# A change to a kernel

A Trainium2 kernel in raw Bass. Each change is traced through the code before it is run; then its result is given, and at the end why.

## The inputs

The reference program's inputs, by name, type and shape:

~~~text
L0_attn_x: float32 [32, 512, 256]
L0_attn_Wq: float32 [256, 256]
L0_attn_bq: float32 [256]
L0_attn_Wk: float32 [256, 256]
L0_attn_bk: float32 [256]
L0_attn_Wv: float32 [256, 256]
L0_attn_bv: float32 [256]
L0_attn_Wo: float32 [256, 256]
L0_attn_bo: float32 [256]
L0_ffn_ln_gamma: float32 [256]
L0_ffn_ln_beta: float32 [256]
L0_ffn_fc1_q: int32 [256, 1024]
L0_ffn_fc1_scales: float32 [2, 1024]
L0_ffn_fc1_bias: float32 [1024]
L0_ffn_fc2_q: int32 [1024, 256]
L0_ffn_fc2_scales: float32 [8, 256]
L0_ffn_fc2_bias: float32 [256]
~~~

## The kernel

This version passes the check below. Parts that the changes do not touch are left out, as marked.

~~~python
from contextlib import ExitStack
import concourse.bass as bass
from concourse import mybir
import numpy as np
F32 = mybir.dt.float32
F32R = mybir.dt.float32r
I32 = mybir.dt.int32
ALU = mybir.AluOpType
ACT = mybir.ActivationFunctionType
P = 128
EPS = 1e-5
class Event:
    def __init__(self, sem, per, step=1, early=0):
        self.sem, self.per, self.step, self.early = sem, per, step, early
    def done(self, instruction):
        return instruction.then_inc(self.sem, self.step)
    def value(self, batch, k):
        return (batch + self.early) * (self.per * self.step) + (k + 1) * self.step
class Waiter:
    def __init__(self, engine, i):
        self.engine, self.i, self.known = engine, i, {}
# ... lines 22 to 24 left out
    def need(self, event, shift=0, k=None):
        k = event.per - 1 if k is None else k
        if self.known.get((id(event), shift), -1) >= k:
            return
        self.known[(id(event), shift)] = k
        value = event.value(self.i + shift, k)
        if not isinstance(value, int) or value > 0:
            self.engine.wait_ge(event.sem, value)
def build(nc, x, wq_t, bq, wk_t, bk, wv_t, bv, wo_t, bo, gamma, beta, q1, sc1, b1, q2, sc2, b2, out):
    B, S, D = x.shape
    F = q1.shape[1]
    HEADS = 16
    HD = D // HEADS
    C = S // P
    T = D // P
    HT = HEADS // T
# ... lines 41 to 46 stand in the diff
    assert D == 2 * P and S == 4 * P and HD == 16 and G1 == T and G2 == FT
    x_v = x.rearrange("b (c p) d -> b p c d", p=P)
    out_v = out.rearrange("b (c p) d -> b p c d", p=P)
    with ExitStack() as ctx:
        def sb(name, shape, dtype=F32):
            return ctx.enter_context(nc.sbuf_tensor(name, shape, dtype))
        def bank(name):
            return ctx.enter_context(nc.psum_tensor(name, [P, 512], F32))
        def sem(name):
            return ctx.enter_context(nc.semaphore(name))
        w_hi = {n: sb(f"w{n}_hi", [P, T, D], F32R) for n in "qkvo"}
        w_lo = {n: sb(f"w{n}_lo", [P, T, D], F32R) for n in "qkvo"}
        w1_q = sb("w1_q", [P, T, F], F32R)
        w2_hi, w2_lo = sb("w2_hi", [P, FT, D], F32R), sb("w2_lo", [P, FT, D], F32R)
# ... lines 61 to 67 stand in the diff
        minus_half = sb("minus_half", [P, C])
        bias_qk = sb("bias_qk", [P, 2, T])
        bias_qkm = sb("bias_qkm", [P, 2, T])
        bias_qk1 = sb("bias_qk1", [P, 2, T])
        scale_1 = sb("scale_1", [P, T, FT])
        bias_1 = sb("bias_1", [P, FT])
        beta_w1 = sb("beta_w1", [P, T, FT])
        bias_1in = sb("bias_1in", [P, FT])
        gamma_c, beta_c, bv_c = sb("gamma_c", [P, T]), sb("beta_c", [P, T]), sb("bv_c", [P, T])
        bias_o = sb("bias_o", [P, D])
        bias_2 = sb("bias_2", [P, D])
        x_in = sb("x_in", [P, C, D])
        xb = sb("xb", [P, C, D])
        x_hat = sb("x_hat", [P, C, D])
        xt_hi, xt_lo = sb("xt_hi", [P, T, S], F32R), sb("xt_lo", [P, T, S], F32R)
# ... lines 83 to 100 stand in the diff
        ve1, rstd1 = sb("ve1", [P, C]), sb("rstd1", [P, C])
        tiny = sb("tiny", [P, 6, C])
        stage_qkvo = {n: t for n, t in zip("qkvo", (phi_q, phi_k, k_tok, x1))}
        half_w2 = [P, FT // 2, D]
# ... lines 105 to 107 left out
        w1_i = [staged(probs[t][:, :, :]) for t in range(T)]
        w2_i = [v_pad[:, 2 * n:2 * n + 2, :, :, :].rearrange("p c r a x -> p (c r a x)").rearrange("p (g n) -> p g n", n=D)
                for n in range(2)]
        sc2_b = [staged(silu_f[:, 2 * n:2 * n + 2, :], half_w2) for n in range(2)]
        w2_f = [hn2, res]
        num = [bank(f"num{t}") for t in range(T)]
        state_acc = bank("state_acc")
        sc = [bank(f"sc{r}") for r in range(2)]
        ring = [bank(f"ring{n}") for n in range(3)]
        USES = ["v1", "ht0", "ht1", "f1a", "f1b", "f2a", "f2b", "f3a", "rb0", "f3b", "rb1", "f4a", "f4b",
                "f5a", "f5b", "f6a", "f6b", "f7a", "f7b", "xt0", "xt1", "k0", "q0", "z0", "z1", "wo0", "wo1"]
        NEXT_USES = {"xt0", "xt1", "k0", "q0"}
# ... lines 120 to 126 stand in the diff
            return state_acc[:, n:n + HT]
        def ring_bank(use):
            return BORROWED[use] if use in BORROWED else ring[USES.index(use) % 3]
        def ev(name, per, **more):
            return Event(sem(name), per, **more)
        load = ev("load", 1, step=16)
        ln1_st = ev("ln1_st", 1)
        ln1_mv = ev("ln1_mv", 1)
        ln1_ve = ev("ln1_ve", 1)
        ln1_r = ev("ln1_r", 1)
        xhat = ev("xhat", 1)
        e_xb = ev("e_xb", 1)
        xt_pe, xt_h, xt_l = ev("xt_pe", T), ev("xt_h", T), ev("xt_l", T)
        qk_pe, qk_exp, qk_clip, phi = ev("qk_pe", 2 * T), ev("qk_exp", 2 * T), ev("qk_clip", 2 * T), ev("phi", 2 * T)
        v_pe, v_sb = ev("v_pe", C // 2), ev("v_sb", C)
# ... lines 142 to 147 stand in the diff
        masked = [ev(f"masked{r}", len(VE_MASKS[r])) for r in range(2)]
        copied, po_masked = ev("copied", len(POOL_MASKS)), ev("po_masked", len(POOL_MASKS))
        def need_masked(w, u, r):
            if u in VE_MASKS[r]:
                w.need(masked[r], 0, VE_MASKS[r].index(u))
            else:
                w.need(po_masked, 0, POOL_MASKS.index(u))
        upd_pe, snap = ev("upd_pe", C - 1), ev("snap", C - 1)
        av_pe = ev("av_pe", U)
        den_pe, rden, rspread, rb_pe, rb_sb = ev("den_pe", 1), ev("rden", 1), ev("rspread", 1), ev("rb_pe", T), ev("rb_sb", T)
        attn, at_h, at_l = ev("attn", T), ev("at_h", T), ev("at_l", T)
        wo_pe, e_x1 = ev("wo_pe", C // 2), ev("e_x1", C // 2)
        ln2_v = ev("ln2_v", 7)
        ln2_p = ev("ln2_p", 2)
        e_hn2 = ev("e_hn2", C)
        F_ = dict(early=1)
        e_hn, res_a, e_res = ev("e_hn", 1, **F_), ev("res_a", 1, **F_), ev("e_res", 1, **F_)
        ht_pe, ht_h, ht_l = ev("ht_pe", T, **F_), ev("ht_h", T, **F_), ev("ht_l", T, **F_)
        f_pe = ev("f_pe", T * FT, **F_)
        f_a, f_b = ev("f_a", FT, **F_), ev("f_b", FT, **F_)
        silu, sh, sl = ev("silu", FT, **F_), ev("sh", FT, **F_), ev("sl", FT, **F_)
        z_pe, e_out = ev("z_pe", C // 2, **F_), ev("e_out", C // 2, **F_)
        store = ev("store", 2, step=16, **F_)
        Waiter.idle = sem("idle")
        p_const, p_bias, p_dma = sem("p_const"), sem("p_bias"), sem("p_dma")
        p_wdma = {n: sem(f"p_wdma_{n}") for n in ("k", "q", "v", "o", "1", "2")}
        p_split_a, p_split_v, p_v, p_pe = sem("p_split_a"), sem("p_split_v"), sem("p_v"), sem("p_pe")
        LAST_READ = {
            "v1": (v_sb, 3), "ht0": (ht_l, 0), "ht1": (ht_l, 1), "rb0": (rb_sb, 0),
            "rb1": (rb_sb, 1), "z0": (e_out, 0), "z1": (e_out, 1), "wo0": (e_x1, 0), "wo1": (e_x1, 1),
            "xt0": (xt_l, 0), "xt1": (xt_l, 1), "k0": (phi, 0), "q0": (phi, 1),
        } | {f"f{j}{ab}": ((f_a, f_b)["ab".index(ab)], j) for j in range(FT) for ab in "ab"}
        def batch_shift(use):
            return -1 if use in FFN_USES else 1 if use in NEXT_USES else 0
        def free_bank(w, use, present):
            if use == "v0":
# ... lines 184 to 193 stand in the diff
            while True:
                earlier = m < 0
                other = USES[m % len(USES)]
                shift = batch_shift(other) - earlier
                exists = other in present or (earlier and not (isinstance(w.i, int) and w.i + shift >= B))
                if USES.index(other) % 3 == USES.index(use) % 3 and exists:
# ... lines 200 to 203 left out
        def pe_split3(e, target, pairs):
            n = 0
            for (lh, ll), (rh, rl) in pairs:
                for a, b in ((lh, rh), (lh, rl), (ll, rh)):
                    last = e.matmul(target, a, b, start=(n == 0), stop=(n == 3 * len(pairs) - 1))
                    n += 1
# ... lines 210 to 216 stand in the diff
            last = pe_split3(e, qk_bank("kq".index(n), m)[:, :], [
                ((w_hi[n][:, t, cols], w_lo[n][:, t, cols]), (xt_hi[:, t, :], xt_lo[:, t, :])) for t in range(T)])
            qk_pe.done(last)
        def pe_tokens(e, w, n, lhs, use, present, event):
            free_bank(w, use, present)
            for h in range(2):
                toks = slice((2 * int(use[-1]) + h) * P, (2 * int(use[-1]) + h + 1) * P)
                last = pe_split3(e, ring_bank(use)[:, h * D:(h + 1) * D], [
                    ((lhs[0][:, t, toks], lhs[1][:, t, toks]), (w_hi[n][:, t, :], w_lo[n][:, t, :])) for t in range(T)])
            event.done(last)
        def pe_transposes(e, w, src, t, use, present, event, chunk_ready=None):
            free_bank(w, use, present)
            for c in range(C):
                if chunk_ready:
                    chunk_ready(c)
                last = e.transpose(ring_bank(use)[:, c * P:(c + 1) * P], src[:, c, t * P:(t + 1) * P], ident[:, :])
            event.done(last)
        def pe_iteration(e, i, A, Fn, N):
            w = Waiter(e, i)
            present = {u for u in USES if (Fn if u in FFN_USES else N if u in NEXT_USES else A)}
# ... lines 237 to 243 left out
            def fc1(j):
# ... lines 245 to 248 left out
                for t in range(T):
                    use = f"f{j}{'ab'[t]}"
                    free_bank(w, use, present)
                    e.matmul(ring_bank(use)[:, :], w1_q[:, t, cols], gt_hi[:, t, :], start=True, stop=False)
                    f_pe.done(e.matmul(ring_bank(use)[:, :], w1_q[:, t, cols], gt_lo[:, t, :], start=False, stop=True))
            def fc2(c):
                if not Fn:
                    return
                w.need(sh, -1)
                w.need(sl, -1)
                n, h = divmod(c, 2)
                if h == 0:
                    free_bank(w, f"z{n}", present)
                toks = slice(c * P, (c + 1) * P)
                last = pe_split3(e, ring_bank(f"z{n}")[:, h * D:(h + 1) * D], [
                    ((s_hi[:, j, toks], s_lo[:, j, toks]), (w2_hi[:, j, :], w2_lo[:, j, :])) for j in range(FT)])
                if h:
                    z_pe.done(last)
            def k_transposes(n):
                w.need(phi, 0, 2)
                free_bank(w, f"kt{n}", present)
                for h in range(2):
                    for t in range(T):
                        c = 2 * n + h
                        last = e.transpose(ring_bank(f"kt{n}")[:, (h * T + t) * P:(h * T + t + 1) * P],
                                           phi_k[:, t, c * P:(c + 1) * P], ident[:, :])
# ... lines 275 to 297 stand in the diff
                if c:
                    w.need(snap, 0, c - 1)
                    e.matmul(num[t][:, c * P:(c + 1) * P], state[:, (c - 1) % 2, t, :], phi_q[:, t, c * P:(c + 1) * P],
                             start=False, stop=False, skip_group_check=True)
            def update_state(c):
# ... lines 303 to 307 left out
                for t in range(T):
                    last = e.matmul(state_acc[:, t * P:(t + 1) * P], k_tok[:, c, t * P:(t + 1) * P],
                                    v_pad[:, c, t * HT // 2:(t + 1) * HT // 2, 0:4:3, :],
                                    start=False, stop=True, skip_group_check=True)
                upd_pe.done(last)
            def values(u):
                c, t = divmod(u, T)
                for r in range(2):
                    need_masked(w, u, r)
                w.need(v_sb, 0, c)
                if c == 0:
                    w.need(phi, 0)
# ... lines 320 to 344 left out
            def project_kq(m):
                if N:
                    w.need(xt_l, 1)
                    pe_projection(e, w, "k", m, 1, present)
                    pe_projection(e, w, "q", m, 1, present)
# ... lines 350 to 362 left out
            if A:
# ... lines 364 to 367 left out
            if A:
                scores(1)
                values(0)
            for u in range(2, U):
                if u < 7:
                    fc1(u + 1)
                if A and 2 <= u < 2 + T:
                    spread_reciprocals(u - 2)
                if A:
# ... lines 377 to 379 left out
                if u == 6 and N:
                    x_transposes()
                if A:
# ... lines 383 to 398 stand in the diff
            return probs[u % 2][:, r * HV:(r + 1) * HV, :]
        def mask_half(e, w, u, r):
            w.need(sc_pe, 0, u)
            if u >= 2:
                w.need(av_pe, 0, u - 2)
            else:
                w.need(av_pe, -1)
            masked[r].done(e.tensor_tensor(
                half_probs(u, r), sc[r][:, :].rearrange("p (h q) -> p h q", h=HV),
                causal[:, None, :].to_broadcast([P, HV, P]), ALU.mult))
        def ve_norm_x(e, w, s):
# ... lines 410 to 418 left out
            ln1_ve.done(e.tensor_scalar(ve1[:, :], mv1[:, :, 1], EPS, None, ALU.add))
        def ve_x_hat(e, w, s, c):
            w.need(ln1_r, s)
            w.need(xt_pe, s - 1)
            last = e.tensor_scalar(x_hat[:, c, :], x_in[:, c, :], mv1[:, c, 0:1], rstd1[:, c:c + 1],
                                   ALU.subtract, ALU.mult)
            if c == C - 1:
                xhat.done(last)
        def ve_lo(e, w, bank_, hi, lo, t, hi_event, shift, event):
            w.need(hi_event, shift, t)
            event.done(e.tensor_tensor(lo[:, t, :], bank_, hi[:, t, :].bitcast(F32), ALU.subtract))
        def ve_iteration(e, i, A, Fn, N, preparation=(None, None, None)):
            w = Waiter(e, i)
            def features(n, s):
                m, is_q = n // 2, n % 2
                w.need(qk_exp, s, n)
                w.need(av_pe, s - 1, U - T + m)
                dst = phi_q if is_q else phi_k
                phi.done(e.scalar_tensor_tensor(
                    out=dst[:, m, :], in0=qk_bank(is_q, m)[:, :], scalar=bias_qk1[:, 1 - is_q, m:m + 1],
                    in1=clip[:, n % 2, :], op0=ALU.add, op1=ALU.max))
            def next_features(n):
                if N:
# ... lines 442 to 458 stand in the diff
                w.need(f_a, -1, j)
                w.need(f_pe, -1, T * j + 1)
                slot = silu_f[:, j % SLOTS, :]
                f_b.done(e.scalar_tensor_tensor(out=slot, in0=ring_bank(f"f{j}b")[:, :], scalar=scale_1[:, 1, j:j + 1],
                                                in1=slot, op0=ALU.mult, op1=ALU.add))
            def mask(u):
                for r in range(1 if u in POOL_MASKS else 2):
                    mask_half(e, w, u, r)
            def snapshot(c):
                w.need(upd_pe, 0, c)
                if c >= 2:
                    w.need(av_pe, 0, T * c - 1)
                else:
                    w.need(av_pe, -1)
                snap.done(e.tensor_tensor(state[:, c % 2, :, :], state_acc[:, 0:T * P].rearrange("p (t f) -> p t f", t=T),
                                          head_ones[:, None, :].to_broadcast([P, T, P]), ALU.mult))
            def reciprocals():
                w.need(den_pe, 0)
                rden.done(e.reciprocal(rden_tok[:, :, :, :], state_acc[:, DEN].rearrange("p (t c h) -> p t c h", t=T, c=C)))
            def final(n):
                w.need(z_pe, -1, n)
                w.need(e_res, -1)
                cs = slice(2 * n, 2 * n + 2)
                e_out.done(e.scalar_tensor_tensor(
                    out=res[:, cs, :], in0=ring_bank(f"z{n}")[:, :].rearrange("p (c d) -> p c d", c=2), scalar=0.5,
                    in1=res[:, cs, :], op0=ALU.mult, op1=ALU.add))
            if Fn:
                for t in range(T):
                    w.need(ht_h, -1, t)
# ... lines 488 to 495 stand in the diff
                mask(0)
                snapshot(0)
                reciprocals()
            if N:
# ... lines 500 to 503 left out
            if A:
                mask(1)
            for u in range(2, U):
                if u < 7:
                    ffn_sum(u + 1)
                if A:
# ... lines 510 to 512 left out
                if N and 2 <= u < 2 + C:
                    ve_x_hat(e, w, 1, u - 2)
                if Fn and 2 <= u < 2 + C:
                    c = u - 2
                    w.need(store, -2)
                    last = e.tensor_scalar(res[:, c, :], x1[:, c, :], mv2[:, c, 0:1], tiny[:, 1, c:c + 1],
                                           ALU.subtract, ALU.mult)
                    if c == C - 1:
                        e_hn.done(last)
                if N and u == 6:
                    for t in range(T):
                        ve_lo(e, w, ring_bank(f"xt{t}")[:, :], xt_hi, xt_lo, t, xt_h, 1, xt_l)
# ... lines 525 to 548 stand in the diff
                for n in range(2):
                    w.need(wo_pe, 0, n)
                    cs = slice(2 * n, 2 * n + 2)
                    e_x1.done(e.tensor_tensor(x1[:, cs, :], ring_bank(f"wo{n}")[:, :].rearrange("p (c d) -> p c d", c=2),
                                              xb[:, cs, :], ALU.add))
# ... lines 554 to 557 left out
                w.alone(ln2_v, 0, 0)
                for c in range(C):
                    last = e.bn_aggr(mv2[:, c, :], stats2[:, c, :])
# ... lines 561 to 574 stand in the diff
                w.need(ht_pe, -1)
# ... lines 576 to 588 stand in the diff
                w.need(pe_event, shift, t)
                event.done(e.activation(hi[:, t, :], ring_bank(use)[:, :], ACT.Copy))
            def ffn_scaled(j):
                if not Fn:
                    return
# ... lines 594 to 599 stand in the diff
                                      bias=bias_1[:, j:j + 1], scale=scale_1[:, 0, j:j + 1]))
            def ffn_silu(j):
                if not Fn:
                    return
                slot = silu_f[:, j % SLOTS, :]
                w.need(f_b, -1, j)
                silu.done(e.activation(slot, slot, ACT.Silu))
                w.need(silu, -1, j)
# ... lines 608 to 622 stand in the diff
                    w.need(qk_pe, s, n)
                    if n >= 2:
                        w.need(phi, s, n - 2)
                    else:
                        w.need(phi, s - 1)
                    part = clip[:, n % 2, :]
                    qk_clip.done(e.activation(part, qk_bank(is_q, m)[:, :], ACT.Relu,
                                              bias=bias_qkm[:, 1 - is_q, m:m + 1], scale=-1.0))
                    w.need(qk_clip, s, n)
                    qk_exp.done(e.activation(part, part, ACT.Exp, scale=-1.0))
            if Fn:
                for t in range(T):
                    w.need(wo_pe, -1)
                    w.need(ht_pe, -1, t)
                    ht_h.done(e.activation(gt_hi[:, t, :], ring_bank(f"ht{t}")[:, :], ACT.Copy,
                                           scale=gamma_c[:, t:t + 1]))
            if A:
                for c in range(C):
                    w.need(v_pe, 0, c // 2)
                    if c == 0:
                        w.need(av_pe, -1)
                    h = c % 2
                    v_sb.done(e.activation(
                        v_pad[:, c, :, 0:4:3, :],
                        ring_bank(f"v{c // 2}")[:, h * D:(h + 1) * D].rearrange("p (r a x) -> p r a x", a=2, x=HD),
                        ACT.Copy))
            if A:
                for n in range(2):
                    w.need(kt_pe, 0, n)
                    w.need(upd_pe, -1)
                    kt_sb.done(e.activation(k_tok[:, 2 * n:2 * n + 2, :],
                                            ring_bank(f"kt{n}")[:, :].rearrange("p (c d) -> p c d", c=2), ACT.Copy))
# ... lines 655 to 658 left out
            if A:
                w.need(rden, 0)
                rspread.done(e.activation(qk[:, :, :].rearrange("p t (c h x) -> p (t c h) x", c=C, x=HD),
                                          rden_tok[:, :, :, :].rearrange("p t c h -> p (t c h)")[:, :, None]
                                          .to_broadcast([P, U * HT, HD]), ACT.Copy))
            ffn_silu(1)
# ... lines 665 to 672 stand in the diff
                    w.need(av_pe, 0, u - 2)
                    copied.done(e.activation(half_probs(u, 1), sc[1][:, :].rearrange("p (h q) -> p h q", h=HV), ACT.Copy))
            for j in range(3, FT - 1):
# ... lines 676 to 680 left out
            copy_scores(FT - 2)
            ffn_scaled(FT - 1)
            if N:
# ... lines 684 to 686 left out
            ffn_silu(FT - 2)
            ffn_silu(FT - 1)
            if N:
                e.activation(table_warm[:, 0:1], ones[:, 0:1], ACT.Exp)
                exponentials(0, 1)
            def attention_hi(t):
# ... lines 693 to 706 stand in the diff
        def po_norm(e, w, s):
            w.need(ln1_ve, s)
            w.need(xhat, s - 1)
            ln1_r.done(e.tensor_tensor(rstd1[:, :], ve1[:, :], minus_half[:, :], ALU.pow))
        def po_xb(e, w, s):
            w.need(load, s)
            w.need(e_x1, s - 1)
            if isinstance(w.i, int) and w.i < 0:
                e.wait_ge(p_v, V_W2)
                e.memset(v_pad[:, :, :, :, :], 0.0).then_inc(p_const, 1)
                e.wait_ge(p_v, V_BIAS_O)
            e_xb.done(e.tensor_tensor(xb[:, :, :], x_in[:, :, :], bias_o[:, None, :].to_broadcast([P, C, D]), ALU.add))
        def po_iteration(e, i, A, Fn, N):
            w = Waiter(e, i)
            def ffn_lo(j):
# ... lines 722 to 725 left out
                sl.done(e.tensor_tensor(s_lo[:, j, :], silu_f[:, j % SLOTS, :], s_hi[:, j, :].bitcast(F32), ALU.subtract))
            if N:
# ... lines 728 to 730 left out
            for j in range(2, FT):
                if A and j in POOL_MASKS:
                    w.need(copied, 0, POOL_MASKS.index(j))
                    po_masked.done(e.tensor_tensor(half_probs(j, 1), half_probs(j, 1),
                                                   causal[:, None, :].to_broadcast([P, HV, P]), ALU.mult))
                ffn_lo(j)
            if Fn:
                w.need(e_hn, -1)
                res_a.done(e.tensor_tensor(res[:, :, :], x1[:, :, :], res[:, :, :], ALU.add))
                w.need(res_a, -1)
# ... lines 741 to 751 stand in the diff
                w.need(ln2_v, 0, 5)
                ln2_p.done(e.tensor_tensor(tiny[:, 4, :], tiny[:, 3, :], minus_half[:, :], ALU.pow))
            if N:
                for t in range(T):
# ... lines 756 to 768 stand in the diff
                    cs = slice(2 * n, 2 * n + 2)
                    store.done(e.dma_start(out_v[i - 1][:, cs, :], res[:, cs, :]))
                if N2 and n == 0:
                    sp_load(e, w, 2, i + 2)
# ... lines 773 to 778 left out
        def early(e, *events):
            for v in events:
                e.sem_inc(v.sem, v.per * v.step)
# ... lines 782 to 784 left out
        V_W2, V_W1, V_BIAS_O, V_BIAS_2 = 3, 4, 5, 6
        CONSTS = 6 + 6 + 1 + 1
        def stage_of(n):
            return stage_qkvo[n][:, 0:T, 0:D]
        @block.sync
        def _(e):
            e.dma_start(x_in[:, :, :], x_v[0]).then_inc(load.sem, 16)
            src = {"q": wq_t, "k": wk_t, "v": wv_t, "o": wo_t}
            for n in WORDER:
                e.dma_start(stage_of(n), src[n].rearrange("(t p) n -> p t n", p=P)).then_inc(p_wdma[n], 16)
            for n in range(2):
                e.dma_start(w2_i[n].bitcast(I32), q2[n * F // 2:(n + 1) * F // 2, :].rearrange("(g p) n -> p g n", p=P))\
                    .then_inc(p_wdma["2"], 16)
                e.dma_start(sc2_b[n],
                            sc2[n * FT // 2:(n + 1) * FT // 2, :].rearrange("(a g) n -> a g n", a=1)
                            .to_broadcast([P, FT // 2, D])).then_inc(p_wdma["2"], 16)
            for t in range(T):
                e.dma_start(w1_i[t].bitcast(I32), q1[t * P:(t + 1) * P, :]).then_inc(p_wdma["1"], 16)
# ... lines 803 to 808 stand in the diff
            sp_iteration(e, B - 2, True, True, True, False)
            sp_iteration(e, B - 1, True, True, False, False)
            sp_iteration(e, B, False, True, False, False)
            e.wait_ge(store.sem, store.value(B - 1, 1))
        @block.scalar
        def _(e):
            with nc.allow_non_contiguous_dma("small bias vectors, a feature per partition"):
                for dst, src in ((bias_qk[:, 0, :], bq), (bias_qk[:, 1, :], bk)):
                    e.dma_start(dst, src.rearrange("(t p) -> p t", p=P)).then_inc(p_bias, 16)
                for dst, src in ((bv_c[:, :], bv), (beta_c[:, :], beta), (gamma_c[:, :], gamma), (bias_1in[:, :], b1),
                                 *((scale_1[:, t, :], sc1[t]) for t in range(T))):
                    e.dma_start(dst, src.rearrange("(t p) -> p t", p=P)).then_inc(p_dma, 16)
            e.dma_start(bias_o[:, :], bo.rearrange("(a d) -> a d", a=1).to_broadcast([P, D])).then_inc(p_dma, 16)
            e.dma_start(bias_2[:, :], b2.rearrange("(a d) -> a d", a=1).to_broadcast([P, D])).then_inc(p_dma, 16)
            for n in WORDER:
                e.wait_ge(p_wdma[n], 16)
                e.activation(w_hi[n][:, :, :], stage_of(n), ACT.Copy).then_inc(p_split_a, 1)
            early(e, ht_h, silu, sh, f_a)
            e.wait_ge(p_v, 2)
            ac_iteration(e, -1, False, False, True)
            e.wait_ge(p_const, CONSTS)
            e.wait_ge(p_v, V_W2)
            for n in range(2):
                e.activation(w2_hi[:, n * FT // 2:(n + 1) * FT // 2, :], w2_f[n][:, :, :], ACT.Copy)\
# ... lines 833 to 835 left out
        def _(e):
            for tile_, value in ((ident, 0.0), (head_ones, 1.0), (causal, 1.0), (head_one, 1.0)):
                e.memset(tile_[:], value).then_inc(p_const, 1)
            e.memset(ones[:, :], 1.0).then_inc(p_const, 1)
            e.memset(minus_half[:, :], -0.5).then_inc(p_const, 1)
            e.wait_ge(p_const, 6)
            n = 6
            def select(ap, compare, base, pattern, mult, fill):
                nonlocal n
                e.affine_select(out=ap, in_=ap, compare_op=compare, fill=fill, base=base, pattern=pattern,
                                channel_multiplier=mult).then_inc(p_const, 1)
                n += 1
                e.wait_ge(p_const, n)
            select(ident[:, :], ALU.not_equal, 0, [[-1, P]], 1, 1.0)
            blocks = head_ones[:, :].rearrange("p (h x) -> p h x", x=HD)
            select(blocks, ALU.is_ge, 0, [[-HD, HT], [0, HD]], 1, 0.0)
            select(blocks, ALU.is_ge, HD - 1, [[HD, HT], [0, HD]], -1, 0.0)
# ... lines 853 to 859 stand in the diff
        @block.vector
        def _(e):
            def weights_lo(names):
                for n in names:
                    e.wait_ge(p_split_a, WORDER.index(n) + 1)
                    e.tensor_tensor(w_lo[n][:, :, :], stage_of(n), w_hi[n][:, :, :].bitcast(F32), ALU.subtract)\
                        .then_inc(p_split_v, 1)
            def projections():
                weights_lo("kq")
                e.wait_ge(p_bias, 16 * 2)
                e.tensor_scalar(bias_qk1[:, :, :], bias_qk[:, :, :], 1.0, None, ALU.add).then_inc(p_v, 1)
                e.tensor_scalar(bias_qkm[:, :, :], bias_qk[:, :, :], -1.0, None, ALU.mult).then_inc(p_v, 1)
            def ffn_weights():
                e.wait_ge(p_wdma["2"], 16 * 4)
                for n in range(2):
                    last = e.scalar_tensor_tensor(out=w2_f[n][:, :, :], in0=w2_i[n].bitcast(I32), scalar=-128.0,
                                                  in1=sc2_b[n], op0=ALU.add, op1=ALU.mult)
                last.then_inc(p_v, 1)
                e.wait_ge(p_wdma["1"], 16 * T)
                for t in range(T):
                    last = e.tensor_scalar(w1_q[:, t, :], w1_i[t].bitcast(I32), -128.0, None, ALU.add)
                last.then_inc(p_v, 1)
# ... lines 882 to 891 stand in the diff
            e.wait_ge(p_v, V_BIAS_2 + 2)
            e.tensor_tensor(bias_1[:, :], beta_w1[:, 0, :], bias_1in[:, :], ALU.add).then_inc(p_v, 1)
            for n in range(2):
                e.wait_ge(p_split_a, len(WORDER) + 1 + n)
                rows = slice(n * FT // 2, (n + 1) * FT // 2)
                last = e.tensor_tensor(w2_lo[:, rows, :], w2_f[n][:, :, :], w2_hi[:, rows, :].bitcast(F32), ALU.subtract)
# ... lines 898 to 900 left out
        def _(e):
            e.wait_ge(p_const, 7)
            early(e, ht_pe, f_pe, z_pe)
            e.wait_ge(p_split_v, 2)
# ... lines 905 to 917 stand in the diff
            e.wait_ge(p_split_v, len(WORDER))
            run(e, pe_iteration)
_INS = ["x", "wq_t", "bq", "wk_t", "bk", "wv_t", "bv", "wo_t", "bo", "gamma", "beta", "q1", "sc1", "b1", "q2", "sc2", "b2"]
# ... lines 921 to 940 left out
~~~

## The check

Each version is built for the chip and then run in the instruction-level simulator with its race detector on. The run must end, and the outputs must be finite and agree with the reference within bounds. A version can fail by a data race, a semaphore race, a deadlock, NaN or inf, wrong values, a read of memory that it has not written, or a refusal by the build. The simulator fills memory that was never written with NaN and refuses most reads of bytes that still belong to an earlier tile.

## Change 1, to the kernel above

~~~diff
--- before.py
+++ after.py
@@ -41,6 +41,8 @@
     FT = F // P
     HALF = P // 2
     U = C * T
+    PAIRS = HT // 2
+    ROWS = 6 * HD
     HV = HT // 2
     G1, G2 = sc1.shape[0], sc2.shape[0]
     SLOTS = 4
@@ -61,7 +63,6 @@
         ident = sb("ident", [P, P])
         head_ones = sb("head_ones", [P, P])
         causal = sb("causal", [P, P])
-        head_col = sb("head_col", [P, HV])
         head_one = sb("head_one", [P, HT])
         ones = sb("ones", [P, 1])
         table_warm = sb("table_warm", [P, 1])
@@ -83,18 +84,19 @@
         clip = sb("clip", [P, 2, S])
         phi_q, phi_k = sb("phi_q", [P, T, S]), sb("phi_k", [P, T, S])
         qk = sb("qk", [P, T, S])
-        rden_tok, rden_f = sb("rden_tok", [P, T, C, HT]), sb("rden_f", [P, T, S])
-        qh_hi, qh_lo = sb("qh_hi", [P, T, HV, S], F32R), sb("qh_lo", [P, T, HV, S], F32R)
-        k_hi, k_lo = sb("k_hi", [P, T, S], F32R), sb("k_lo", [P, T, S], F32R)
+        rden_tok = sb("rden_tok", [P, T, C, HT])
+        k_stack, q_stack = sb("k_stack", [ROWS, T, PAIRS, S], F32R), sb("q_stack", [ROWS, T, PAIRS, 2, S], F32R)
         k_tok = sb("k_tok", [P, C, D])
         v_pad = sb("v_pad", [P, C, HT * T // 2, 4, HD])
         probs = [sb(f"probs{n}", [P, HT, P]) for n in range(2)]
         state = sb("state", [P, 2, T, P])
         gt_hi, gt_lo = sb("gt_hi", [P, T, S], F32R), sb("gt_lo", [P, T, S], F32R)
         x1 = sb("x1", [P, C, D])
-        hn2 = sb("hn2", [P, C, D])
+        hn2 = x_hat
         res = sb("res", [P, C, D])
         silu_f = sb("silu_f", [P, SLOTS, S])
+        k_hi, k_lo = (silu_f[:, n * T:(n + 1) * T, :] for n in range(2))
+        q_hi, q_lo = (tile_[:, :, :].rearrange("p h q -> p (h q)").rearrange("p (t s) -> p t s", t=T) for tile_ in probs)
         s_hi, s_lo = sb("s_hi", [P, FT, S], F32R), sb("s_lo", [P, FT, S], F32R)
         stats1, stats2 = sb("stats1", [P, C, 6]), sb("stats2", [P, C, 6])
         mv1, mv2 = sb("mv1", [P, C, 2]), sb("mv2", [P, C, 2])
@@ -120,7 +122,7 @@
         BORROWED = {"v0": state_acc, "kt0": sc[0], "kt1": sc[1], "f0a": num[0], "f0b": num[1]}
         FFN_USES = {"ht0", "ht1", "z0", "z1"} | {f"f{j}{ab}" for j in range(FT) for ab in "ab"}
         def qk_bank(is_q, m):
-            return num[is_q] if m else ring_bank("kq"[is_q] + "0")
+            return sc[is_q] if m else ring_bank("kq"[is_q] + "0")
         DEN = slice(T * P, T * P + U * HT)
         def den_acc(t, c):
             n = T * P + (t * C + c) * HT
@@ -142,6 +144,7 @@
         kt_pe, kt_sb = ev("kt_pe", C // 2), ev("kt_sb", C // 2)
         kcum, qkcum = ev("kcum", T), ev("qkcum", T)
         e_kh, e_kl, e_qh, e_ql = ev("e_kh", T), ev("e_kl", T), ev("e_qh", T), ev("e_ql", T)
+        k_moved, q_moved = ev("k_moved", 1, step=16 * 3 * PAIRS), ev("q_moved", 1, step=16 * 3 * HT)
         sc_pe = ev("sc_pe", U)
         POOL_MASKS = (2, 3, 4, 5)
         VE_MASKS = [range(U), [u for u in range(U) if u not in POOL_MASKS]]
@@ -184,10 +187,10 @@
                 w.need(snap, -1)
                 return
             if use in ("kt0", "kt1"):
-                w.need(masked[int(use[-1])], -1)
+                w.need(phi, 0, 2 + int(use[-1]))
                 return
             if use in ("f0a", "f0b"):
-                w.need(*((phi, 0, 3) if "v1" in present else (attn, -1)))
+                w.need(attn, -1, "ab".index(use[-1]))
                 return
             n = USES.index(use)
             m = n - 1
@@ -210,7 +213,7 @@
             return last
         def pe_projection(e, w, n, m, s, present):
             if m:
-                w.need(attn, s - 1)
+                w.need(masked["kq".index(n)], s - 1)
             else:
                 free_bank(w, n + "0", present)
             cols = slice(m * P, (m + 1) * P)
@@ -275,23 +278,20 @@
                 kt_pe.done(last)
             def scores(u):
                 c, t = divmod(u, T)
-                w.need(e_kl, 0, t)
                 if u == 0:
                     w.need(kt_sb, 0)
+                    w.need(k_moved, 0)
+                    w.need(q_moved, 0)
                 toks = slice(c * P, (c + 1) * P)
-                for n, (ks, qs) in enumerate(((k_hi, qh_hi), (k_lo, qh_hi), (k_hi, qh_lo))):
-                    if n == 0:
-                        w.need(e_qh, 0, t)
-                    if n == 2:
-                        w.need(e_ql, 0, t)
-                    for r in range(2):
-                        if r and u - 1 in POOL_MASKS:
-                            w.need(copied, 0, POOL_MASKS.index(u - 1))
-                        elif u:
-                            need_masked(w, u - 1, r)
-                        half = slice(r * HALF, (r + 1) * HALF)
-                        last = e.matmul(sc[r][:, :], ks[half, t, toks], qs[half, t, :, toks],
-                                        start=(n == 0), stop=(n == 2))
+                for r in range(2):
+                    if r and u - 1 in POOL_MASKS:
+                        w.need(copied, 0, POOL_MASKS.index(u - 1))
+                    elif u:
+                        need_masked(w, u - 1, r)
+                    for n in range(2):
+                        pair = 2 * r + n
+                        last = e.matmul(sc[r][:, 2 * n * P:2 * (n + 1) * P], k_stack[:, t, pair, toks],
+                                        q_stack[:, t, pair, :, toks], start=True, stop=True)
                 sc_pe.done(last)
             def from_state(u):
                 c, t = divmod(u, T)
@@ -383,16 +383,16 @@
                     from_state(u - 1)
                     values(u - 1)
             project_kq(0)
-            fc2(0)
             if A:
                 from_state(U - 1)
                 values(U - 1)
+            project_kq(1)
+            fc2(0)
             fc2(1)
             if A:
                 w.need(at_l)
                 for n in range(2):
                     pe_tokens(e, w, "o", (gt_hi, gt_lo), f"wo{n}", present, wo_pe)
-            project_kq(1)
             fc2(2)
             fc2(3)
         def half_probs(u, r):
@@ -442,17 +442,13 @@
                     features(n, 1)
             def cumulate(t, s):
                 w.need(phi, s, 2 * t)
-                w.need(rb_pe, s - 1)
+                w.need(at_h, s - 1, t)
                 kcum.done(e.tensor_tensor_scan(qk[:, t, :], ones[:, 0:1].to_broadcast([P, S]), phi_k[:, t, :], 0.0,
                                                ALU.mult, ALU.add))
             def split_lo(t, s):
-                w.need(sc_pe, s - 1, U - T + t)
                 w.need(e_qh, s, t)
-                for v in range(HV):
-                    last = e.scalar_tensor_tensor(
-                        out=qh_lo[:, t, v, :], in0=phi_q[:, t, :], scalar=head_col[:, v:v + 1],
-                        in1=qh_hi[:, t, v, :].bitcast(F32), op0=ALU.mult, op1=ALU.subtract)
-                e_ql.done(last)
+                w.need(av_pe, s - 1)
+                e_ql.done(e.tensor_tensor(q_lo[:, t, :].bitcast(F32R), phi_q[:, t, :], q_hi[:, t, :], ALU.subtract))
             def ffn_sum(j):
                 if not Fn:
                     return
@@ -488,8 +484,6 @@
                     ht_l.done(e.scalar_tensor_tensor(
                         out=gt_lo[:, t, :], in0=ring_bank(f"ht{t}")[:, :], scalar=gamma_c[:, t:t + 1],
                         in1=gt_hi[:, t, :].bitcast(F32), op0=ALU.mult, op1=ALU.subtract))
-            if A:
-                split_lo(1, 0)
             ffn_sum(0)
             ffn_sum(1)
             if A:
@@ -525,24 +519,30 @@
             def attention(t):
                 w.need(rb_sb, 0, t)
                 w.need(av_pe, 0, U - T + t)
-                attn.done(e.tensor_tensor(rden_f[:, t, :], num[t][:, :], rden_f[:, t, :], ALU.mult))
+                attn.done(e.tensor_tensor(qk[:, t, :], num[t][:, :], qk[:, t, :], ALU.mult))
             if A:
                 attention(0)
             if preparation[1]:
                 preparation[1]()
             next_features(0)
+            if A:
+                ve_lo(e, w, qk[:, 0, :], gt_hi, gt_lo, 0, at_h, 0, at_l)
             next_features(1)
+            if A:
+                attention(1)
             if preparation[2]:
                 preparation[2]()
-            if A:
-                ve_lo(e, w, rden_f[:, 0, :], gt_hi, gt_lo, 0, at_h, 0, at_l)
-                attention(1)
-                ve_lo(e, w, rden_f[:, 1, :], gt_hi, gt_lo, 1, at_h, 0, at_l)
+            if N:
+                split_lo(0, 1)
+            if A:
+                ve_lo(e, w, qk[:, 1, :], gt_hi, gt_lo, 1, at_h, 0, at_l)
+            next_features(2)
+            next_features(3)
+            if N:
+                split_lo(1, 1)
+                cumulate(0, 1)
             if Fn:
                 final(0)
-            if N:
-                split_lo(0, 1)
-                cumulate(0, 1)
             if A:
                 w.need(e_xb)
                 w.need(e_res, -1)
@@ -561,14 +561,14 @@
                 ln2_v.done(last)
                 w.need(ln2_v, 0, 1)
                 ln2_v.done(e.tensor_scalar(tiny[:, 0, :], mv2[:, :, 1], EPS, None, ALU.add))
-                next_features(2)
+                if N:
+                    cumulate(1, 1)
                 w.need(ln2_p, 0, 0)
                 ln2_v.done(e.tensor_tensor(tiny[:, 2, :], tiny[:, 1, :], tiny[:, 1, :], ALU.mult))
                 w.need(ln2_v, 0, 3)
                 ln2_v.done(e.tensor_tensor(tiny[:, 2, :], tiny[:, 2, :], mv2[:, :, 1], ALU.mult))
                 w.need(ln2_v, 0, 4)
                 ln2_v.done(e.tensor_scalar(tiny[:, 3, :], tiny[:, 2, :], EPS, None, ALU.add))
-                next_features(3)
                 w.need(ln2_p, 0, 1)
                 ln2_v.done(e.tensor_tensor(tiny[:, 5, :], tiny[:, 4, :], tiny[:, 1, :], ALU.mult))
                 w.need(ln2_v)
@@ -576,13 +576,10 @@
                 for c in range(C):
                     e_hn2.done(e.tensor_scalar(hn2[:, c, :], x1[:, c, :], mv2[:, c, 0:1], tiny[:, 5, c:c + 1],
                                                ALU.subtract, ALU.mult))
-            else:
-                next_features(2)
-                next_features(3)
+            elif N:
+                cumulate(1, 1)
             if Fn:
                 final(1)
-            if N:
-                cumulate(1, 1)
         def ac_iteration(e, i, A, Fn, N):
             w = Waiter(e, i)
             def transposed_hi(use, t, pe_event, hi, shift, event):
@@ -594,6 +591,8 @@
                 w.need(f_pe, -1, T * j)
                 if j >= SLOTS:
                     w.need(sl, -1, j - SLOTS)
+                elif A:
+                    w.need(k_moved, 0)
                 else:
                     w.need(sl, -2)
                 f_a.done(e.activation(silu_f[:, j % SLOTS, :], ring_bank(f"f{j}a")[:, :], ACT.Identity,
@@ -608,15 +607,15 @@
                 w.need(z_pe, -2)
                 sh.done(e.activation(s_hi[:, j, :], slot, ACT.Copy))
             def k_split_hi(t, s):
-                w.need(sc_pe, s - 1, U - T + t)
+                if isinstance(i, int) and i < 0:
+                    e.wait_ge(p_v, V_W1)
+                w.need(sl, s - 2)
                 w.need(phi, s, 2 * t)
-                e_kh.done(e.activation(k_hi[:, t, :], phi_k[:, t, :], ACT.Copy))
-            def q_split_hi(t, s, heads=range(HV)):
+                e_kh.done(e.activation(k_hi[:, t, :].bitcast(F32R), phi_k[:, t, :], ACT.Copy))
+            def q_split_hi(t, s):
                 w.need(phi, s, 2 * t + 1)
-                for v in heads:
-                    last = e.activation(qh_hi[:, t, v, :], phi_q[:, t, :], ACT.Copy, scale=head_col[:, v:v + 1])
-                if v == HV - 1:
-                    e_qh.done(last)
+                w.need(av_pe, s - 1)
+                e_qh.done(e.activation(q_hi[:, t, :].bitcast(F32R), phi_q[:, t, :], ACT.Copy))
             def exponentials(t, s):
                 for n in (2 * t, 2 * t + 1):
                     m, is_q = n // 2, n % 2
@@ -665,8 +664,7 @@
             def reciprocals_out(t):
                 if A:
                     w.need(rb_pe, 0, t)
-                    w.need(at_l, -1, t)
-                    rb_sb.done(e.activation(rden_f[:, t, :], ring_bank(f"rb{t}")[:, :], ACT.Copy))
+                    rb_sb.done(e.activation(qk[:, t, :], ring_bank(f"rb{t}")[:, :], ACT.Copy))
             def copy_scores(u):
                 if A and u in POOL_MASKS:
                     w.need(sc_pe, 0, u)
@@ -693,14 +691,13 @@
                 if A:
                     w.need(attn, 0, t)
                     w.need(f_pe, -1)
-                    at_h.done(e.activation(gt_hi[:, t, :], rden_f[:, t, :], ACT.Copy))
+                    at_h.done(e.activation(gt_hi[:, t, :], qk[:, t, :], ACT.Copy))
             attention_hi(0)
             if N:
                 k_split_hi(0, 1)
-                q_split_hi(0, 1, range(HV // 2))
             attention_hi(1)
             if N:
-                q_split_hi(0, 1, range(HV // 2, HV))
+                q_split_hi(0, 1)
                 exponentials(1, 1)
                 k_split_hi(1, 1)
                 q_split_hi(1, 1)
@@ -741,11 +738,10 @@
                 e_res.done(e.tensor_tensor(res[:, :, :], res[:, :, :], bias_2[:, None, :].to_broadcast([P, C, D]), ALU.add))
             def split_lo(t, s):
                 w.need(e_kh, s, t)
-                w.need(sc_pe, s - 1, U - T + t)
-                e_kl.done(e.tensor_tensor(k_lo[:, t, :], phi_k[:, t, :], k_hi[:, t, :].bitcast(F32), ALU.subtract))
+                e_kl.done(e.tensor_tensor(k_lo[:, t, :].bitcast(F32R), phi_k[:, t, :], k_hi[:, t, :], ALU.subtract))
             if N:
                 split_lo(0, 1)
-                po_xb(e, w, 1)
+                split_lo(1, 1)
             if A:
                 w.need(ln2_v, 0, 2)
                 ln2_p.done(e.tensor_tensor(tiny[:, 1, :], tiny[:, 0, :], minus_half[:, :], ALU.pow))
@@ -756,13 +752,35 @@
                     w.need(kcum, 1, t)
                     w.need(phi, 1, 2 * t + 1)
                     qkcum.done(e.tensor_tensor(qk[:, t, :], qk[:, t, :], phi_q[:, t, :], ALU.mult))
-                split_lo(1, 1)
+                po_xb(e, w, 1)
         def sp_load(e, w, s, batch):
             w.need(xhat, s - 1)
             w.need(e_xb, s - 1)
             load.done(e.dma_start(x_in[:, :, :], x_v[batch]))
+        def sp_stack_k(e, w, s):
+            w.need(sc_pe, s - 1)
+            w.need(e_kh, s)
+            w.need(e_kl, s)
+            for pair in range(PAIRS):
+                rows = slice(2 * HD * pair, 2 * HD * (pair + 1))
+                for n, part in enumerate((k_hi, k_lo, k_hi)):
+                    e.dma_start(k_stack[2 * HD * n:2 * HD * (n + 1), :, pair, :].bitcast(F32), part[rows, :, :])\
+                        .then_inc(k_moved.sem, 16)
+        def sp_stack_q(e, w, s):
+            w.need(e_qh, s)
+            w.need(e_ql, s)
+            for head in range(HT):
+                pair, odd = divmod(head, 2)
+                rows = slice(HD * head, HD * (head + 1))
+                for n, part in enumerate((q_hi, q_hi, q_lo)):
+                    first = HD * (2 * n + odd)
+                    e.dma_start(q_stack[first:first + HD, :, pair, odd, :].bitcast(F32), part[rows, :, :])\
+                        .then_inc(q_moved.sem, 16)
         def sp_iteration(e, i, A, Fn, N, N2):
             w = Waiter(e, i)
+            if N:
+                sp_stack_k(e, w, 1)
+                sp_stack_q(e, w, 1)
             for n in range(2):
                 if Fn:
                     w.need(e_out, -1, n)
@@ -803,6 +821,8 @@
             early(e, store)
             w = Waiter(e, -1)
             sp_load(e, w, 2, 1)
+            e.wait_ge(p_const, CONSTS - 1)
+            sp_iteration(e, -1, False, False, True, False)
             sp_iteration(e, 0, True, False, True, True)
             with e.Fori(1, B - 2) as i:
                 sp_iteration(e, i, True, True, True, True)
@@ -853,7 +873,7 @@
             select(head_one[:, :], ALU.is_ge, 0, [[-HD, HT]], 1, 0.0)
             select(head_one[:, :], ALU.is_ge, HD - 1, [[HD, HT]], -1, 0.0)
             select(causal[:, :], ALU.is_ge, 0, [[1, P]], -1, 0.0)
-            e.tensor_tensor(head_col[:, :], head_one[:, 0:HV], head_one[:, HV:HT], ALU.add).then_inc(p_const, 1)
+            e.memset(q_stack[:, :, :, :, :].bitcast(F32), 0.0).then_inc(p_const, 1)
             early(e, res_a, e_res, sl)
             po_iteration(e, -1, False, False, True)
             run(e, po_iteration)
@@ -882,10 +902,10 @@
             early(e, ht_l, f_b, e_out, e_hn)
             ve_iteration(e, -1, False, False, True, (projections, lambda: weights_lo("vo"), ffn_weights))
             e.wait_ge(p_pe, 1)
-            e.tensor_tensor(bias_o[:, :], sc[0][:, 0:D], bias_o[:, :], ALU.add).then_inc(p_v, 1)
+            e.tensor_tensor(bias_o[:, :], num[0][:, 0:D], bias_o[:, :], ALU.add).then_inc(p_v, 1)
             e.tensor_scalar(bias_2[:, :], bias_2[:, :], 0.5, None, ALU.mult).then_inc(p_v, 1)
             e.wait_ge(p_pe, 2)
-            e.tensor_tensor(beta_w1[:, :, :], sc[1][:, 0:T * FT].rearrange("p (t j) -> p t j", t=T), scale_1[:, :, :],
+            e.tensor_tensor(beta_w1[:, :, :], num[1][:, 0:T * FT].rearrange("p (t j) -> p t j", t=T), scale_1[:, :, :],
                             ALU.mult).then_inc(p_v, 1)
             e.wait_ge(p_v, V_BIAS_2 + 1)
             e.tensor_tensor(beta_w1[:, 0, :], beta_w1[:, 0, :], beta_w1[:, 1, :], ALU.add).then_inc(p_v, 1)
@@ -905,13 +925,13 @@
             pe_iteration(e, -1, False, False, True)
             e.wait_ge(p_dma, 16 * DMAS)
             for t in range(T):
-                last = e.matmul(sc[0][:, 0:D], bv_c[:, t:t + 1].to_broadcast([P, P]), stage_of("o")[:, t, :],
+                last = e.matmul(num[0][:, 0:D], bv_c[:, t:t + 1].to_broadcast([P, P]), stage_of("o")[:, t, :],
                                 start=(t == 0), stop=(t == T - 1))
             last.then_inc(p_pe, 1)
             e.wait_ge(p_v, V_W1)
             for t in range(T):
                 for j in range(FT):
-                    last = e.matmul(sc[1][:, t * FT + j:t * FT + j + 1], w1_q[:, t, j * P:(j + 1) * P].bitcast(F32),
+                    last = e.matmul(num[1][:, t * FT + j:t * FT + j + 1], w1_q[:, t, j * P:(j + 1) * P].bitcast(F32),
                                     beta_c[:, t:t + 1], start=True, stop=True)
             last.then_inc(p_pe, 1)
             e.wait_ge(p_v, V_BIAS_2 + 1)
~~~

### Trace

1. The hunks in order.
   - Constants PAIRS=4 and ROWS=96 are added; `head_col` goes.
   - `rden_f`, `qh_hi/lo` and the old `k_hi/lo` go. `k_stack` and `q_stack` arrive, `hn2 = x_hat`, k_hi/k_lo become views of `silu_f`, q_hi/q_lo views of `probs`.
   - The m=1 projections move from `num` to `sc`. `k_moved` and `q_moved` are new. The waits for kt, f0 and m=1 change.
   - `scores` uses 96-row stacked matmuls. PE issues `project_kq(1)` earlier.
   - Vector: `cumulate`, `split_lo` and `attention` (now in `qk`) change, with a new tail order.
   - ACT: splits, `ffn_scaled`, `rb_sb` and `at_h` change.
   - Pool: both k splits come first and `po_xb` last.
   - Sync: 12 k moves and 24 q moves per batch, plus a prologue iteration.
   - The p_const increment of `head_col` becomes a `q_stack` memset. The bias matmuls move from `sc` to `num`.

2. Space and shapes. Added per partition: k_stack 2·4·512·4 = 16 KiB and q_stack 32 KiB. Removed: qh 32, k_hi/lo 8, rden_f 4, hn2 4 KiB, and `head_col`. The total does not grow. A probs tile has 8·128 = 1024 elements = T·S, so the q views fit; silu_f slots 0–1 and 2–3 give k_hi and k_lo.

3. Arithmetic of the stacks. For pair p, rows 32n to 32n+31 of k_stack take heads 2p and 2p+1 of (k_hi, k_lo, k_hi). For head 2p+odd, q_stack rows 16(2n+odd) onward take (q_hi, q_hi, q_lo). The other 16 rows of each group must be zero, from the memset. The sum is hi·hi + lo·hi + hi·lo, as before. With pair = 2r+n, column block 2n+odd of sc[r] is head 4r+2n+odd, which is what `half_probs` expects. Each output has 256 columns, half a 2 KiB bank. The second `start=True` clears bits and not data, as the Trainium skill's PSUM page states, and nothing accumulates later, so the first half survives.

4. Are all q_stack bytes written before the first read? Pool counts 6 memsets, 6 selects, then the new memset as 13; v_pad is 14. Sync waits `CONSTS - 1` = 13 before any stack DMA. The DMAs fill the remaining rows. All 96 rows of k_stack are filled by n=0..2. Uninitialised reads are excluded here.

5. Move counts. k: 4·3 DMAs of 16 = 192 = the step. q: 8·3·16 = 384 = the step. Can the next batch's increments satisfy an earlier wait? `sp_stack_k` first waits `sc_pe` of the previous batch, and scores(0) of that batch waited for both full counts. The waits ask for full totals, as the DMA page requires. q comes after k on the same issuing queue, and e_ql follows `av_pe`, so overwriting q_stack is also ordered.

6. silu_f shared with k. `k_split_hi` waits `sl` of the batch just finished, which waited sh; silu is earlier on ACT than sh. Pool writes k_lo after e_kh. Next iteration, `ffn_scaled` j<4 waits `k_moved`, which follows e_kh, e_kl and the DMA reads. At i=0 FFN is absent, so does anything keep k_hi of batch 1 off the DMA reads of batch 0? `phi(1,0)` waits av_pe(0,6), behind scores that waited k_moved. At i=B the branch keeps `sl,-2`, and no k split ran in B-1. In the prologue, `p_v >= V_W1` = 4 follows the reads of sc2_b in silu_f and w1_i in probs.

7. probs shared with q. Both q_hi and q_lo writes wait all eight av_pe. Masks and copies of the next batch wait sc_pe, which waits q_moved. Thus the DMA reads end before a mask overwrites them.

8. hn2 = x_hat. hn2 is written after `xt_l` on Vector, which waited xt_h and therefore the transposes of x_hat. Next iteration's x_hat write at u=2 follows ht_l, behind ht_h and ht_pe. In the prologue w2_f[0] lands in x_hat after those transposes; w2_lo waits ACT's p_split_a and precedes the next x_hat write, with Vector's waits on ln1_st and ln1_mv between them. This closes too.

9. Banks. `project_kq(1)` writes sc[0] and sc[1] after masked[0] and masked[1], u=7; the ACT copies up to u=5 precede the later matmul into sc[1]. kt0 waits phi 2 (last reader of sc[0]), kt1 phi 3. scores(0) waits kt_sb. f0a/f0b wait attn 0/1, the last readers of num. The bias results in num are read before p_v reaches 7, which PE waits for before its loop.

10. qk reuse. Sequence: qkcum, den_pe, rden, rspread, rb_pe, rb_sb, attn, at_h, at_l, cumulate. `attention` waits rb_sb; at_h waits attn; at_l waits at_h; cumulate(t) waits at_h and comes after split_lo(1), whose wait on e_qh 1 leads back through phi 3 to both at_l on Vector. Would rb_sb(0) overwrite what the second spread still reads? The body of `spread_reciprocals` is left out; rspread's layout puts t outermost and rb_sb writes only qk[:, t, :].

11. Deadlock. Vector runs attention(0), features 0, at_l 0, features 1, attention(1), split_lo(0), at_l 1, features 2 and 3, split_lo(1). ACT runs exponentials 0–1, at_h 0, k split 0, at_h 1, q split 0, exponentials 2–3, k and q split 1. Features 0 needs exponential 0, already ahead of at_h 0. Split_lo(0) needs at_h 1, whose attn 1 is already issued. Features 2 needs PE's `project_kq(1)`, now ahead of fc2. wo1 needs final(0), after split_lo(1), with no PE dependence on wo. Pool's split_lo(1) needs features 2. Sync's stores come after the stacks, and nothing leading to the stacks needs those stores. Loading i+2 now waits the later e_xb, itself free of that load. In the prologue e_xb waits V_BIAS_O = 5, reached through PE and the scalar queue's DMAs, with no stack in the way.

12. Operands. ACT, Vector and Pool write the split parts as F32R; DMAs copy F32 to F32 bits without a cast. The 96 rows start at partition 0, and the 16-row offsets occur only in DMAs. Whether the builder objects to F32R matmul operands filled by DMA is not stated in the Trainium skill; this is the residual risk.

13. Forecast. No fault is found. The riskiest new access is k_hi written over silu_f while the FFN of another batch and the stack DMAs use it; `w.need(sl, s - 2)` closes one side and `w.need(k_moved, 0)` the other. A pass is expected, with some doubt over the builder's F32R rules and the left-out spread.

Verdict before the run: it passes the check (chance of passing: 80 in 100).

### Result

The version passed the check. It also gave the right result on a Trainium2 chip.

## Why change 1 passed

A near version failed with a data race:

~~~text
PsumBankConflict: PSUM bank conflict (core 0): Activation READ(sc0) and the earlier PE WRITE(sc0) both use PSUM bank 3, partitions 0-31, and nothing orders them: the earlier instruction is PE instruction #34 and engine Activation is only synchronized with PE instructions through #26.
Prior Instruction I-1677 :  PE Matmult out=[dt.float32@sc0_set:[[512, 128], [1, 256]]] in=[dt.float32@x1_set+256:[[1024, 128], [1, 256]], dt.float32@bv_c_set+1:[[2, 128], [0, 128]]] start_tensor_calc=False stop_tensor_calc=True tile_size=(128, 128) tile_position=(0, 0)  update:S[p_pe]++1
[cut]
~~~

From that version to this one:

~~~diff
--- before.py
+++ after.py
@@ -903,8 +903,8 @@
             ve_iteration(e, -1, False, False, True, (projections, lambda: weights_lo("vo"), ffn_weights))
             e.wait_ge(p_pe, 1)
-            e.tensor_tensor(bias_o[:, :], sc[0][:, 0:D], bias_o[:, :], ALU.add).then_inc(p_v, 1)
+            e.tensor_tensor(bias_o[:, :], num[0][:, 0:D], bias_o[:, :], ALU.add).then_inc(p_v, 1)
             e.tensor_scalar(bias_2[:, :], bias_2[:, :], 0.5, None, ALU.mult).then_inc(p_v, 1)
             e.wait_ge(p_pe, 2)
-            e.tensor_tensor(beta_w1[:, :, :], sc[1][:, 0:T * FT].rearrange("p (t j) -> p t j", t=T), scale_1[:, :, :],
+            e.tensor_tensor(beta_w1[:, :, :], num[1][:, 0:T * FT].rearrange("p (t j) -> p t j", t=T), scale_1[:, :, :],
                             ALU.mult).then_inc(p_v, 1)
             e.wait_ge(p_v, V_BIAS_2 + 1)
@@ -926,5 +926,5 @@
             e.wait_ge(p_dma, 16 * DMAS)
             for t in range(T):
-                last = e.matmul(sc[0][:, 0:D], bv_c[:, t:t + 1].to_broadcast([P, P]), stage_of("o")[:, t, :],
+                last = e.matmul(num[0][:, 0:D], bv_c[:, t:t + 1].to_broadcast([P, P]), stage_of("o")[:, t, :],
                                 start=(t == 0), stop=(t == T - 1))
             last.then_inc(p_pe, 1)
@@ -932,5 +932,5 @@
             for t in range(T):
                 for j in range(FT):
-                    last = e.matmul(sc[1][:, t * FT + j:t * FT + j + 1], w1_q[:, t, j * P:(j + 1) * P].bitcast(F32),
+                    last = e.matmul(num[1][:, t * FT + j:t * FT + j + 1], w1_q[:, t, j * P:(j + 1) * P].bitcast(F32),
                                     beta_c[:, t:t + 1], start=True, stop=True)
             last.then_inc(p_pe, 1)
~~~

The change sends the m=1 projections to `return sc[is_q] if m else ring_bank("kq"[is_q] + "0")`. In the prologue, `pe_iteration(e, -1, False, False, True)` therefore leaves K and Q projections in sc[0] and sc[1] for ACT's `qk_clip` and Vector's `features` to read. PE then waits only `e.wait_ge(p_dma, 16 * DMAS)` before the first bias matmuls. Nothing there waits for those reads.

The near version kept the bias product in `sc[0][:, 0:D]`. Its message names that write: the `bv_c_set+1` operand and `S[p_pe]++1` make it the t=1 matmul, PE instruction #34, while ACT was synchronized only through #26. The ACT read is likely the `qk_clip` activation of K, m=1. The near version kept the other bias product in sc[1] as well, and the message shown does not name that bank.

`last = e.matmul(num[0][:, 0:D], ...` and its num[1] twin keep this version right, because the printed prologue puts nothing else in num. Vector reads both results before p_v reaches 7, and PE waits `e.wait_ge(p_v, V_BIAS_2 + 1)`, which is 7, before `run(e, pe_iteration)`. In the kernel before the change the roles were exchanged: projections in num, bias products in sc. The deciding rule is the message's bank conflict; the PSUM page of the Trainium skill says the same per bank and quadrant.

The trace in hindsight. The forecast was right. Step 9 holds the deciding place, "read before p_v reaches 7": the count is 2 bias terms, w2, w1, bias_o, bias_2, then beta_w1, which is 7. It checked num after the bias matmuls but did not ask what still read sc in the prologue, the near version's fault; step 13 ranked silu_f as riskiest instead. Recounts agree: 48 KiB added against 48 KiB removed plus `head_col`; 192 and 384 per batch; 13 of 14 p_const increments. Step 10 rested on the left-out `spread_reciprocals`. The result settles step 12's doubt over F32R operands filled by DMA, and the chip's right result supports step 10's reading.

To carry over. When a change moves a buffer's role to another PSUM bank, check the one-off prologue code that uses that bank too: where it follows the new tenant on the same bank and quadrant, as in the near version, and nothing orders it after that tenant's readers, a wait that covers those readers or a move to a bank with none cures it.
